# A change to a kernel

A Trainium2 kernel in raw Bass. Each change is traced through the code before it is run; then its result is given, and at the end why.

## The inputs

The reference program's inputs, by name, type and shape:

~~~text
x: float32 [64, 64, 256]
ctx_2048: float32 [64, 64, 256]
L0_attn_Wq: float32 [256, 2048]
L0_attn_Wk: float32 [256, 512]
L0_attn_Wv: float32 [256, 512]
L0_attn_Wo: float32 [2048, 256]
L0_xattn_wq: float32 [256, 2048]
L0_xattn_wk: float32 [256, 512]
L0_xattn_wv: float32 [256, 512]
L0_xattn_wo: float32 [2048, 256]
L0_xattn_wk_ctx: float32 [256, 512]
L0_xattn_wv_ctx: float32 [256, 512]
L0_xattn_q_norm_w: float32 [128]
L0_xattn_k_norm_w: float32 [128]
L0_ffn_w_gate: float32 [1024, 256]
L0_ffn_w_up: float32 [1024, 256]
L0_ffn_w_down: float32 [256, 1024]
L1_attn_q_weight: float32 [256, 256]
L1_attn_k_weight: float32 [256, 256]
L1_attn_v_weight: float32 [256, 256]
L1_attn_o_weight: float32 [256, 256]
L1_attn_q_bias: float32 [256]
L1_attn_k_bias: float32 [256]
L1_attn_v_bias: float32 [256]
L1_attn_o_bias: float32 [256]
L1_xattn_Wq: float32 [256, 256]
L1_xattn_Wk: float32 [64, 256]
L1_xattn_Wv: float32 [64, 256]
L1_xattn_Wfc: float32 [256, 256]
L1_xattn_bfc: float32 [256]
L1_ffn_input2: float32 [256, 256]
L1_ffn_scale: float32 []
L1_ffn_scale1: float32 []
~~~

## The kernel

This version passes the check below. Parts that the changes do not touch are left out, as marked.

~~~python
import concourse.bass as bass
from concourse import mybir
from contextlib import ExitStack
F32 = mybir.dt.float32
F32R = mybir.dt.float32r
BF16 = mybir.dt.bfloat16
FP8 = mybir.dt.float8e4
ALU = mybir.AluOpType
ACT = mybir.ActivationFunctionType
AX = mybir.AxisListType
D = 256
C = D // 128
S = 64
# ... lines 14 to 17 left out
def nth(turn, per_turn, k, unit=1):
    return turn * (per_turn * unit) + (k * unit + 1)
def hold(engine, passed):
    engine.sem_inc(passed, 1)
def product(pe, out, left, right, start, stop):
    pe.matmul(out, left[0], right[0], start=start, stop=False)
    pe.matmul(out, left[0], right[1], start=False, stop=False)
    return pe.matmul(out, left[1], right[0], start=False, stop=stop)
def parts(split):
    return split(0), split(1)
# ... lines 28 to 44 left out
class Shared:
    def __init__(self, nc, ctx, t, turns):
        self.nc, self.t, self.turns = nc, t, turns
        self.x = ctx.enter_context(nc.sbuf_tensor("sh_x", [128, NT, D], F32))
        self.bank = [ctx.enter_context(nc.psum_tensor(f"bank{b}", [128, 512], F32)) for b in range(8)]
        self.ident = ctx.enter_context(nc.sbuf_tensor("sh_ident", [128, 128], F32))
# ... lines 51 to 58 left out
def residual_stats(dve, sh, turn, n_tiles, y, y_ready, res_ready, stats_ready, meanvar_ready, norm_done):
    dve.wait_ge(norm_done, nth(turn, 1, 0))
    for r in range(n_tiles):
        dve.wait_ge(y_ready, nth(turn, n_tiles, r + 1))
        dve.tensor_tensor(sh.res[:, r:r + 1, :], y[r].rearrange("p (a n) -> p a n", a=1),
                          sh.x[:, bass.ds(turn * n_tiles + r, 1), :], ALU.add).then_inc(res_ready, 1)
    for r in range(n_tiles):
        dve.wait_ge(res_ready, nth(turn, n_tiles, r + 1))
        dve.bn_stats(sh.stats[:, r, :], sh.res[:, r, :]).then_inc(stats_ready, 1)
    for r in range(n_tiles):
        dve.wait_ge(stats_ready, nth(turn, n_tiles, r + 1))
        hold(dve, sh.passed_dve)
        dve.bn_aggr(sh.meanvar[:, r, :], sh.stats[:, r, :]).then_inc(meanvar_ready, 1)
def normalise(pool, sh, turn, n_tiles, meanvar_ready, norm_step, norm_done):
# ... lines 73 to 83 left out
    pool.tensor_tensor(sh.x[:, bass.ds(turn * n, n), :], sh.res[:, 0:n, :],
                       sh.shift[:, 0:n].unsqueeze(2).to_broadcast([128, n, D]), ALU.subtract).then_inc(norm_step, 1)
    pool.wait_ge(norm_step, nth(turn, 5, 5))
    pool.sem_inc(norm_done, 1)
def self_attention_block(nc, sh):
    t = sh.t
    H, G, HD = 16, 4, 128
    R = H // G
# ... lines 92 to 94 left out
    with ExitStack() as ctx:
        def sb(name, shape, dt=F32):
            return ctx.enter_context(nc.sbuf_tensor("a_" + name, shape, dt))
        def sem(name):
            s = nc.alloc_semaphore("a_" + name)
            looped.append(s)
            return s
# ... lines 102 to 108 left out
        xT = sb("xT", [128, 2, C, T2], F32R)
# ... lines 110 to 117 left out
        with nc.sbuf_tensor("a_stage", [128, 2, C * H * HD], F32) as stage:
# ... lines 119 to 125 left out
        bA, bS, bP, bO, bY = sh.bank[0:2], sh.bank[2], sh.bank[3], sh.bank[4:6], sh.bank[6:8]
# ... lines 127 to 138 left out
        x_high = sem("x_high")
        x_low = sem("x_low")
# ... lines 141 to 155 left out
        y_ready = sem("y_ready")
        res_ready, stats_ready, meanvar_ready = sem("res_ready"), sem("stats_ready"), sem("meanvar_ready")
        norm_step, norm_done = sem("norm_step"), sem("norm_done")
        block = ctx.enter_context(nc.Block())
        n_turns = sh.turns // 2
        @block.sync
        def _(sp):
# ... lines 163 to 165 left out
            sp.dma_start(xT_in[:, :, :], t["xT"][0]).then_inc(xT_loaded, 16)
            sp.dma_start(raw_q, t["L0_attn_Wq"].rearrange("(c p) n -> p c n", p=128)).then_inc(w_loaded[1], 16)
            sp.dma_start(cos[:, :], t["cosT"]).then_inc(tables_loaded, 16)
            sp.dma_start(sh.ident[:, :], t["ident"]).then_inc(tables_loaded, 16)
# ... lines 170 to 172 left out
            with sp.Fori(1, n_turns) as i:
                sp.wait_ge(x_low, nth(i - 1, 1, 1))
                sp.dma_start(xT_in[:, :, :], t["xT"][bass.ds(i, 1), :, :, :].rearrange("a p c n -> (a p) c n")).then_inc(xT_loaded, 16)
        @block.tensor
        def _(pe):
# ... lines 178 to 232 left out
            def project_out(i, g):
                pe.wait_ge(o_low, nth(i, 2 * G, 2 * g + 2))
                if g == 0:
                    pe.wait_ge(res_ready, nth(i, 2, 0))
                for r in range(2):
# ... lines 238 to 240 left out
                    if g == G - 1:
                        last.then_inc(y_ready, 1)
            def turn(now, before):
                if before is not None:
                    scores(before, 0)
                if now is not None:
                    pe.wait_ge(x_low, nth(now, 1, 1))
# ... lines 248 to 279 left out
        def _(dve):
            dve.wait_ge(tables_loaded, 32)
            for k, (folded, raw) in enumerate(((folded_k, raw_k), (folded_q, raw_q))):
                dve.wait_ge(w_loaded[k], 16)
                for c in range(C):
                    halves = raw[:, c, :].rearrange("p (h a e) -> p h a e", a=2, e=HD // 2)
                    out = folded[:, c, :].rearrange("p (h a e) -> p h a e", a=2, e=HD // 2)
                    dve.tensor_tensor(out[:, :, 0, :], halves[:, :, 0, :], halves[:, :, 1, :], ALU.subtract).then_inc(w_folded, 1)
# ... lines 288 to 291 left out
            def low_x(i):
                dve.wait_ge(x_high, nth(i, 1, 1))
                dve.tensor_tensor(xT[:, 1], xT_in[:, :, :], xT[:, 0].bitcast(F32), ALU.subtract).then_inc(x_low, 1)
# ... lines 295 to 310 left out
            def maximum(i, g):
# ... lines 312 to 315 left out
                dve.tensor_tensor(probs[:, g % 2, :].rearrange("p (a k) -> p a k", k=S), sc,
                                  mx[:, g % 2, :].unsqueeze(2).to_broadcast([128, 8, S]), ALU.subtract).then_inc(scores_used, 1)
# ... lines 318 to 323 left out
            def low_o(i, g):
                for b in range(2):
                    dve.wait_ge(o_taken, nth(i, 2 * G, 2 * g + b + 1))
                    dve.tensor_tensor(of_batch(1, g, b), bO[b][:, :].rearrange("p (r h q) -> p r h q", r=2, h=R),
                                      of_batch(0, g, b).bitcast(F32), ALU.subtract).then_inc(o_low, 1)
# ... lines 329 to 355 left out
        def _(act):
# ... lines 357 to 362 left out
            def high_x(i):
                act.wait_ge(xT_loaded, nth(i, 1, 1, 16))
                act.wait_ge(proj_ready, nth(i, 12, 0))
                act.copy(xT[:, 0], xT_in[:, :, :]).then_inc(x_high, 1)
            def take_v(i, r):
                act.wait_ge(proj_ready, nth(i, 12, 10 + r + 1))
                act.wait_ge(o_ready, nth(i, 2 * G, 0))
                act.copy(v[:, r, :], bA[r][:, :]).then_inc(proj_act, 1)
# ... lines 371 to 373 left out
            def take_pT(i, g):
                act.wait_ge(pT_ready, nth(i, G, g + 1))
                act.copy(pT[:, g % 2, :, :], bP[:, :].rearrange("p (r n) -> p r n", r=2)).then_inc(pT_taken, 1)
            def take_o(i, g):
                for b in range(2):
                    act.wait_ge(o_ready, nth(i, 2 * G, 2 * g + b + 1))
                    act.copy(of_batch(0, g, b), bO[b][:, :].rearrange("p (r h q) -> p r h q", r=2, h=R)).then_inc(o_taken, 1)
# ... lines 381 to 401 left out
        def _(pool):
# ... lines 403 to 406 left out
            with pool.Fori(0, n_turns) as i:
                for g in range(G):
                    pool.wait_ge(rs_ready, nth(i, G, g + 1))
                    pr = probs[:, g % 2, :].rearrange("p (a k) -> p a k", k=S)
                    pool.tensor_tensor(pr, pr, rs[:, g % 2, :].unsqueeze(2).to_broadcast([128, 8, S]), ALU.mult).then_inc(probs_ready, 1)
                normalise(pool, sh, i, 2, meanvar_ready, norm_step, norm_done)
def cross_attention_block(nc, sh):
    t = sh.t
    H, G, HD = 16, 4, 128
    R = H // G
# ... lines 417 to 422 left out
    with ExitStack() as ctx:
        looped = []
        def sb(name, shape, dt=F32):
            return ctx.enter_context(nc.sbuf_tensor("b_" + name, shape, dt))
        def sem(name):
            s = nc.alloc_semaphore("b_" + name)
            looped.append(s)
            return s
# ... lines 431 to 441 left out
        x_in = sb("x_in", [128, D])
        xT = sb("xT", [128, 2, C, 128], F32R)
# ... lines 444 to 447 left out
        with nc.sbuf_tensor("b_stage_q", [128, C, H * HD], F32) as stage:
# ... lines 449 to 462 left out
        with nc.sbuf_tensor("b_stage_o", [128, H, D], F32) as stage:
            full_o = stage[:, :, :]
        oT = sb("oT", [128, 2, H, 128], F32R)
        bA, bT, bS, bP, bO, bY = sh.bank[0:2], sh.bank[2:4], sh.bank[4], sh.bank[5], sh.bank[6], sh.bank[7]
# ... lines 467 to 475 left out
        x_low = sem("x_low")
        o_low = sem("o_low")
        x_in_ready = sem("x_in_ready")
# ... lines 479 to 489 left out
        turned = sem("turned")
# ... lines 491 to 502 left out
        y_ready = sem("y_ready")
        res_ready, stats_ready, meanvar_ready = sem("res_ready"), sem("stats_ready"), sem("meanvar_ready")
        norm_step, norm_done = sem("norm_step"), sem("norm_done")
# ... lines 506 to 514 left out
        def _(sp):
# ... lines 516 to 528 left out
            with sp.Fori(1, sh.turns) as i:
                sp.wait_ge(ctx_low, nth(i - 1, 1, 1))
                sp.dma_start(ctx_in[:, :, :], t["ctxT"][bass.ds(i, 1)].rearrange("a p c n -> (a p) c n")).then_inc(ctx_loaded, 16)
        @block.tensor
        def _(pe):
            pe.wait_ge(w_ready, len(pieces) - 1)
            pe.wait_ge(masks_ready, 2)
            def turn_x(i):
                pe.wait_ge(x_in_ready, nth(i, 1, 1))
# ... lines 538 to 540 left out
                last.then_inc(turned, 1)
# ... lines 542 to 549 left out
            def q_proj(i, g):
                project(i, Q + g, xT, wq[:, :, :, g * R * HD:(g + 1) * R * HD])
            def turn_unit(i, unit):
# ... lines 553 to 555 left out
                for h in range(R):
                    last = pe.transpose(bT[j % 2][:, h * 128:(h + 1) * 128], rows[:, unit, h * 128:(h + 1) * 128], sh.ident[:, :])
                last.then_inc(turned, 1)
# ... lines 559 to 568 left out
            def transpose_probs(i, g):
                pe.wait_ge(probs_ready, nth(i, G, g + 1))
                pe.wait_ge(pT_taken, nth(i, G, g))
                for j in range(4):
                    last = pe.transpose(bP[:, j * 128:(j + 1) * 128], probs[:, g % 2, j * 128:(j + 1) * 128], sh.ident[:, :])
# ... lines 574 to 582 left out
            def project_out(i, g):
                pe.wait_ge(o_low, nth(i, G, g + 1))
                if g == 0:
                    pe.wait_ge(res_ready, nth(i, 1, 0))
                for h in range(g * R, (g + 1) * R):
                    last = product(pe, bY[:, 0:D], parts(lambda a: oT[:, a, h, :]), parts(lambda a: wo[:, a, h, :]),
                                   start=(h == 0), stop=(h == H - 1))
                if g == G - 1:
                    last.then_inc(y_ready, 1)
            def turn(now, before):
                if before is not None:
                    scores(before, 0)
                if now is not None:
# ... lines 596 to 598 left out
                    pe.wait_ge(x_low, nth(now, 1, 1))
                    project(now, K, xT, wk)
# ... lines 601 to 611 left out
                if now is not None:
                    project(now, VC, ctxT, wvc)
                    project(now, V, xT, wv)
# ... lines 615 to 630 left out
            with pe.Fori(1, sh.turns) as i:
                turn(i, i - 1)
            turn(None, sh.turns - 1)
        @block.vector
        def _(dve):
# ... lines 636 to 638 left out
            for n in range(2):
                dve.tensor_tensor(rope_a[:, n, :], cos, norm_w[:, n, :], ALU.mult).then_inc(tables, 1)
                for a in range(2):
                    dve.tensor_tensor(rope_b[:, n, a * HALF:(a + 1) * HALF], sin[:, a * HALF:(a + 1) * HALF],
                                      norm_w[:, n, (1 - a) * HALF:(2 - a) * HALF], ALU.mult).then_inc(tables, 1)
            dve.wait_ge(tables, 6)
            def low_ctx(i):
                dve.wait_ge(ctx_high, nth(i, 1, 1))
                dve.tensor_tensor(ctxT[:, 1], ctx_in[:, :, :], ctxT[:, 0].bitcast(F32), ALU.subtract).then_inc(ctx_low, 1)
            def low_x(i):
                dve.wait_ge(turned_taken, nth(i, NU + 1, 1))
                dve.tensor_tensor(xT[:, 1], bT[0][:, 0:D].rearrange("p (c n) -> p c n", c=C), xT[:, 0].bitcast(F32),
                                  ALU.subtract).then_inc(x_low, 1)
            def low_o(i, g):
                dve.wait_ge(o_taken, nth(i, G, g + 1))
                heads = slice(g * R, (g + 1) * R)
                dve.tensor_tensor(oT[:, 1, heads].rearrange("p h (b q) -> p b h q", b=2),
                                  bO[:, :].rearrange("p (b h q) -> p b h q", b=2, h=R),
                                  oT[:, 0, heads].bitcast(F32).rearrange("p h (b q) -> p b h q", b=2), ALU.subtract).then_inc(o_low, 1)
            def rope(i, unit):
# ... lines 659 to 661 left out
                dve.wait_ge(turned, nth(i, NU + 1, 0))
                dve.wait_ge(normed, nth(i, NU, max(unit - 1, 0)))
                if unit == KC:
                    dve.tensor_tensor(slot.rearrange("p (h e) -> p h e", h=R), src.rearrange("p (h e) -> p h e", h=R),
                                      norm_w[:, 1, :].unsqueeze(1).to_broadcast([128, R, HD]), ALU.mult).then_inc(roped_part, 1)
                    return
                w = 1 if unit == K else 0
                dve.tensor_tensor(slot.rearrange("p (h e) -> p h e", h=R), src.rearrange("p (h e) -> p h e", h=R),
                                  rope_a[:, w, :].unsqueeze(1).to_broadcast([128, R, HD]), ALU.mult).then_inc(roped_part, 1)
                sw = swapped[:, unit % 2, :].rearrange("p (h a e) -> p h a e", a=2, e=HALF)
                sr = src.rearrange("p (h a e) -> p h a e", a=2, e=HALF)
                for a in range(2):
                    dve.tensor_tensor(sw[:, :, a, :], sr[:, :, 1 - a, :],
                                      rope_b[:, w, a * HALF:(a + 1) * HALF].unsqueeze(1).to_broadcast([128, R, HALF]),
                                      ALU.mult).then_inc(roped_part, 1)
# ... lines 677 to 683 left out
            def take_v(i, own):
                dve.wait_ge(proj_ready, nth(i, N_PROJ, VC + own + 1))
                dve.wait_ge(o_ready, nth(i, G, 0))
                for b in range(2):
                    last = dve.tensor_copy(v[own * S:(own + 1) * S, b, :], bA[(VC + own) % 2][b * S:(b + 1) * S, :])
                last.then_inc(v_taken, 1)
            def maximum(i, g):
# ... lines 691 to 694 left out
                dve.tensor_tensor(probs[:, g % 2, :].rearrange("p (a k) -> p a k", k=128), sc,
                                  mx[:, g % 2, :].unsqueeze(2).to_broadcast([128, R, 128]), ALU.subtract).then_inc(scores_used, 1)
# ... lines 697 to 702 left out
            def turn(now, before):
# ... lines 704 to 725 left out
                if before is not None:
                    residual_stats(dve, sh, before, 1, [bY[:, 0:D]], y_ready, res_ready, stats_ready, meanvar_ready, norm_done)
            turn(0, None)
            split_low(dve, pieces[-1], len(pieces) - 1, w_high, w_ready)
            with dve.Fori(1, sh.turns) as i:
                turn(i, i - 1)
            turn(None, sh.turns - 1)
        @block.scalar
        def _(act):
# ... lines 735 to 738 left out
            act.copy(causal[:, :], probs[:, 0, :]).then_inc(masks_ready, 1)
            act.copy(ident16[:, :], sh.ident[:, :]).then_inc(masks_ready, 1)
            def copy_x(i):
                act.wait_ge(turned, nth(i, NU + 1, 0))
                act.copy(x_in[:, :].rearrange("p (a n) -> p a n", a=1), sh.x[:, bass.ds(i, 1), :]).then_inc(x_in_ready, 1)
            def high_ctx(i):
                act.wait_ge(ctx_loaded, nth(i, 1, 1, 16))
                act.wait_ge(proj_ready, nth(i, N_PROJ, 0))
                act.copy(ctxT[:, 0], ctx_in[:, :, :]).then_inc(ctx_high, 1)
            def take_x(i):
                act.wait_ge(turned, nth(i, NU + 1, 1))
                act.wait_ge(proj_ready, nth(i, N_PROJ, 0))
                act.copy(xT[:, 0], bT[0][:, 0:D].rearrange("p (c n) -> p c n", c=C)).then_inc(turned_taken, 1)
            def square(i, unit):
                act.wait_ge(proj_ready, nth(i, N_PROJ, unit + 1))
                act.wait_ge(ss_ready, nth(i, NU, max(unit - 2, 0)))
                act.copy(raw[:, unit % 3, :], bA[unit % 2][:, :]).then_inc(proj_taken, 1)
# ... lines 756 to 758 left out
            def take_turned(i, unit):
                j = 1 + unit
                act.wait_ge(turned, nth(i, NU + 1, j + 1))
                act.wait_ge(scores_ready, nth(i, G, 0))
                src = bT[j % 2][:, :].rearrange("p (h b q) -> p h b q", h=R, b=2)
                if unit < Q:
                    last = act.copy(kT[:, :, :, unit, :], src)
                else:
                    last = act.copy(qT[:, unit - Q].rearrange("p b h q -> p h b q"), src)
# ... lines 768 to 771 left out
            def take_pT(i, g):
                act.wait_ge(pT_ready, nth(i, G, g + 1))
                act.copy(pT[:, g % 2].rearrange("p b (a h) q -> p a b (h q)", a=2),
                         bP[:, :].rearrange("p (a b n) -> p a b n", a=2, b=2)).then_inc(pT_taken, 1)
            def take_o(i, g):
                act.wait_ge(o_ready, nth(i, G, g + 1))
                act.copy(oT[:, 0, g * R:(g + 1) * R, :].rearrange("p h (b q) -> p b h q", b=2),
# ... lines 779 to 808 left out
            with act.Fori(1, sh.turns) as i:
                turn(i, i - 1)
            turn(None, sh.turns - 1)
        @block.gpsimd
        def _(pool):
            def norm(i, unit):
# ... lines 815 to 820 left out
                pool.tensor_scalar(rms[:, u, :], ss[:, u, :], 1.0 / HD, RMS_EPS, ALU.mult, ALU.add).then_inc(rms_step, 1)
# ... lines 822 to 827 left out
                pool.tensor_tensor(r, r, rms[:, u, :].unsqueeze(2).to_broadcast([128, R, HD]), ALU.mult).then_inc(normed, 1)
            def norm_probs(i, g):
                pool.wait_ge(rs_ready, nth(i, G, g + 1))
                pr = probs[:, g % 2, :].rearrange("p (a k) -> p a k", k=128)
                pool.tensor_tensor(pr, pr, rs[:, g % 2, :].unsqueeze(2).to_broadcast([128, R, 128]), ALU.mult).then_inc(probs_ready, 1)
            def turn(now, before):
                for n in range(NU):
                    if before is not None and n < G:
                        norm_probs(before, n)
                    if now is not None:
                        norm(now, n)
                if before is not None:
                    normalise(pool, sh, before, 1, meanvar_ready, norm_step, norm_done)
            turn(0, None)
            with pool.Fori(1, sh.turns) as i:
                turn(i, i - 1)
            turn(None, sh.turns - 1)
def gated_mlp_block(nc, sh):
    t = sh.t
    F = 1024
    J = F // 128
    with ExitStack() as ctx:
        looped = []
        def sb(name, shape, dt=F32):
            return ctx.enter_context(nc.sbuf_tensor("c_" + name, shape, dt))
        def sem(name):
            s = nc.alloc_semaphore("c_" + name)
            looped.append(s)
            return s
        full = [sb(name, [128, 2048]) for name in ("full_g", "full_u", "full_d")]
        wg = sb("wg", [128, 2, C, F], F32R)
        wu = sb("wu", [128, 2, C, F], F32R)
        wd = sb("wd", [128, 2, J, D], F32R)
# ... lines 861 to 878 stand in the diff
        h_low = sem("h_low")
# ... lines 880 to 886 stand in the diff
                turn(i, i + 1)
            turn(n_turns - 1, None)
        @block.sync
        def _(sp):
            for s in looped:
                sp.sem_inc(s, 1)
            for n, name in enumerate(("w_gateT", "w_upT", "w_downT")):
                sp.dma_start(pieces[n][2], t[name].rearrange("(c p) n -> p c n", p=128)).then_inc(w_loaded[n], 16)
        @block.tensor
# ... lines 896 to 937 stand in the diff
            gate_up(0, 1)
            pe.wait_ge(w_ready, 3)
            turns_of(pe, turn)
# ... lines 941 to 952 stand in the diff
            def turn(cur, front):
                for j in range(1, J):
                    gated(cur, j)
                    low_h(cur, j - 1)
                if front is not None:
                    low_x(front)
# ... lines 959 to 965 stand in the diff
            gated(0, 0)
            turns_of(dve, turn)
# ... lines 968 to 983 stand in the diff
                    act.wait_ge(y_ready, nth(i, 2, 0))
                act.copy(hT[:, 0, j, :], h[:, j % 2, :]).then_inc(h_high, 1)
            def turn(cur, front):
                if front is not None:
                    copy_x(front)
                for j in range(1, J):
                    gate(cur, j)
                    high_h(cur, j - 1)
                if front is not None:
                    take_x(front)
                high_h(cur, J - 1)
                if front is not None:
                    gate(front, 0)
            copy_x(0)
            take_x(0)
            for n, piece in enumerate(pieces):
                act.wait_ge(w_loaded[n], 16)
                split_high(act, piece, w_high)
            gate(0, 0)
# ... lines 1003 to 1009 stand in the diff
    def __init__(self, nc, sb, sem, sh, name, count):
        self.sh, self.count = sh, count
        self.scaled, self.halved, self.squared = (sb(f"{name}_{k}", [128, 512]) for k in ("scaled", "halved", "squared"))
        self.clamped, self.clamped_half, self.mask, self.infinite = (
            sb(f"{name}_{k}", [128, 512]) for k in ("clamped", "clamped_half", "mask", "infinite"))
        self.small8, self.large8 = sb(name + "_small8", [128, 512], FP8), sb(name + "_large8", [128, 512], FP8)
        self.q = sb(name + "_q", [128, 512], BF16)
        self.scaled_ready = sem(name + "_scaled_ready")
        self.taken = sem(name + "_taken")
        self.step = sem(name + "_step")
        self.ready = sem(name + "_ready")
    def act(self, act, i, src, scale):
        act.activation(self.scaled[:, :], src, ACT.Copy, scale=scale).then_inc(self.scaled_ready, 1)
        act.wait_ge(self.scaled_ready, self.count(i, 3, 1))
        act.activation(self.halved[:, :], self.scaled[:, :], ACT.Copy, scale=0.5).then_inc(self.scaled_ready, 1)
        act.activation(self.squared[:, :], self.scaled[:, :], ACT.Square).then_inc(self.scaled_ready, 1)
    def dve(self, dve, i, q_free=None):
        top = self.LARGE
        if q_free:
            dve.wait_ge(self.ready, self.count(i, 1, 0))
        dve.wait_ge(self.scaled_ready, self.count(i, 3, 3))
        dve.tensor_scalar(self.infinite[:, :], self.squared[:, :], self.TOO_LARGE * self.TOO_LARGE, self.HUGE,
                          ALU.is_gt, ALU.mult).then_inc(self.taken, 1)
        dve.tensor_scalar(self.mask[:, :], self.squared[:, :], top * top, None, ALU.is_gt).then_inc(self.taken, 1)
        dve.tensor_scalar(self.clamped[:, :], self.scaled[:, :], top, -top, ALU.min, ALU.max).then_inc(self.taken, 1)
# ... lines 1035 to 1041 left out
        dve.scalar_tensor_tensor(out=self.mask[:, :], in0=self.infinite[:, :], scalar=self.HUGE, in1=self.mask[:, :],
                                 op0=ALU.mult, op1=ALU.add).then_inc(self.step, 1)
        dve.wait_ge(self.step, self.count(i, 5, 2))
        hold(dve, self.sh.passed_dve)
        dve.scalar_tensor_tensor(out=self.clamped[:, :], in0=self.large8[:, :], scalar=2.0, in1=self.small8[:, :],
                                 op0=ALU.mult, op1=ALU.subtract).then_inc(self.step, 1)
        dve.wait_ge(self.step, self.count(i, 5, 4))
        hold(dve, self.sh.passed_dve)
        dve.tensor_tensor(self.clamped[:, :], self.clamped[:, :], self.mask[:, :], ALU.mult).then_inc(self.step, 1)
# ... lines 1051 to 1054 left out
        dve.tensor_tensor(self.q[:, :], self.clamped[:, :], self.small8[:, :], ALU.add).then_inc(self.ready, 1)
def fp8_matmul_block(nc, sh):
    t = sh.t
    with ExitStack() as ctx:
        looped = []
        def sb(name, shape, dt=F32):
            return ctx.enter_context(nc.sbuf_tensor("f_" + name, shape, dt))
        def once(name):
            return nc.alloc_semaphore("f_" + name)
        def sem(name):
            s = once(name)
            looped.append(s)
            return s
# ... lines 1068 to 1071 left out
        x_in = sb("x_in", [128, 2, D])
# ... lines 1073 to 1075 left out
        bT, bY = sh.bank[0], sh.bank[6:8]
# ... lines 1077 to 1079 left out
        x_in_ready, turned = sem("x_in_ready"), sem("turned")
        y_ready = sem("y_ready")
        y_scaled = sem("y_scaled")
        res_ready, stats_ready, meanvar_ready = sem("res_ready"), sem("stats_ready"), sem("meanvar_ready")
        norm_step, norm_done = sem("norm_step"), sem("norm_done")
        n_turns = sh.turns // 2
        block = ctx.enter_context(nc.Block())
        def other_turns(engine, turn):
            with engine.Fori(0, n_turns - 1) as i:
                turn(i, i + 1)
            turn(n_turns - 1, None)
        @block.sync
        def _(sp):
# ... lines 1093 to 1097 left out
            with sp.Fori(0, n_turns) as i:
                sp.wait_ge(norm_done, nth(i, 1, 1))
                sp.dma_start(t["out"].rearrange("(n p) d -> p n d", p=128)[:, bass.ds(2 * i, 2), :],
                             sh.x[:, bass.ds(2 * i, 2), :]).then_inc(written, 16)
            sp.wait_ge(written, 16 * n_turns)
        @block.tensor
        def _(pe):
            def turn(cur, front):
                if front is not None:
                    pe.wait_ge(x_in_ready, nth(front, 1, 1))
                    pe.wait_ge(qx.scaled_ready, nth(front, 3, 0))
                    for r in range(2):
                        for c in range(C):
                            last = pe.transpose(bT[:, c * 256 + r * 128:c * 256 + (r + 1) * 128],
                                                x_in[:, r, c * 128:(c + 1) * 128], sh.ident[:, :])
                    last.then_inc(turned, 1)
                if cur is not None:
                    pe.wait_ge(qx.ready, nth(cur, 1, 1))
                    pe.wait_ge(y_scaled, nth(cur, 2, 0))
                    for r in range(2):
                        for c in range(C):
                            last = pe.matmul(bY[r][:, 0:D], qx.q[:, c * 256 + r * 128:c * 256 + (r + 1) * 128],
                                             qw.q[:, c * D:(c + 1) * D], start=(c == 0), stop=(c == C - 1))
                        last.then_inc(y_ready, 1)
            turn(None, 0)
            pe.wait_ge(qw.ready, 1)
            other_turns(pe, turn)
        @block.vector
        def _(dve):
            def turn(cur, front):
                if front is not None:
                    qx.dve(dve, front, (y_ready, nth(front, 2, 0)))
                if cur is not None:
                    residual_stats(dve, sh, cur, 2, [y_sb[:, r, :] for r in range(2)], y_scaled, res_ready, stats_ready, meanvar_ready, norm_done)
# ... lines 1132 to 1136 left out
            dve.tensor_tensor(unscale[:, :], inverse[:, 0:1], inverse[:, 1:2], ALU.mult).then_inc(unscale_step, 1)
            other_turns(dve, turn)
        @block.scalar
        def _(act):
            def turn(cur, front):
                if front is not None:
                    act.wait_ge(turned, nth(front, 1, 0))
                    act.copy(x_in[:, :, :], sh.x[:, bass.ds(front * 2, 2), :]).then_inc(x_in_ready, 1)
                    act.wait_ge(turned, nth(front, 1, 1))
                    act.wait_ge(qx.taken, nth(front, 4, 0))
                    qx.act(act, front, bT[:, :], scales[:, 0:1])
                if cur is not None:
                    act.wait_ge(res_ready, nth(cur, 2, 0))
                    for r in range(2):
                        act.wait_ge(y_ready, nth(cur, 2, r + 1))
                        act.activation(y_sb[:, r, :], bY[r][:, 0:D], ACT.Copy, scale=unscale[:, 0:1]).then_inc(y_scaled, 1)
# ... lines 1153 to 1159 left out
        def _(pool):
            with pool.Fori(0, n_turns) as i:
                normalise(pool, sh, i, 2, meanvar_ready, norm_step, norm_done)
# ... lines 1163 to 1168 left out
        if all(a is not None for a in args):
            step(*args)
    return maybe
class NarrowHeads:
# ... lines 1173 to 1177 left out
    def __init__(self, nc, sh, ctx, prefix, k_split):
        self.nc, self.sh, self.k_split = nc, sh, k_split
        self.looped = []
        def sb(name, shape, dt=F32):
            return ctx.enter_context(nc.sbuf_tensor(prefix + name, shape, dt))
        def sem(name):
            s = nc.alloc_semaphore(prefix + name)
            self.looped.append(s)
            return s
        self.sb, self.sem = sb, sem
        self.bA, self.bS, self.bP, self.bO, self.bX = sh.bank[0:2], sh.bank[2:4], sh.bank[4], sh.bank[5:7], sh.bank[7]
        self.x_in = sb("x_in", [128, 2, D])
# ... lines 1190 to 1205 left out
        self.x_in_ready = sem("x_in_ready")
# ... lines 1207 to 1225 left out
        self.y_ready = sem("y_ready")
        self.y_read = sem("y_read")
        self.res_ready, self.stats_ready, self.meanvar_ready = sem("res_ready"), sem("stats_ready"), sem("meanvar_ready")
        self.norm_step, self.norm_done = sem("norm_step"), sem("norm_done")
# ... lines 1230 to 1232 left out
    def take_selections(self, act):
        act.wait_ge(self.sel_loaded, 32)
        act.copy(self.sel_q[:, :, :].rearrange("p a n -> p (a n)"), self.sel_stage[:, 0]).then_inc(self.sel_ready, 1)
        act.copy(self.sel_k[:, :], self.sel_stage[:, 1]).then_inc(self.sel_ready, 1)
# ... lines 1237 to 1246 left out
    def turn_rows(self, pe, rows, turned):
        for r in range(2):
            for c in range(C):
                last = pe.transpose(self.bX[:, c * 256 + r * 128:c * 256 + (r + 1) * 128],
                                    rows[:, r, c * 128:(c + 1) * 128], self.sh.ident[:, :])
        last.then_inc(turned, 1)
    def stack_q(self, pe, i, u):
# ... lines 1254 to 1256 left out
        for gg in range(2):
            g = 2 * u + gg
            o = self.bA[n % 2][:, gg * 256:(gg + 1) * 256]
# ... lines 1260 to 1263 left out
    def stack_k(self, pe, i, u):
# ... lines 1265 to 1268 left out
        for gg in range(2):
            g = 2 * u + gg
            o = self.bA[n % 2][:, gg * 256:(gg + 1) * 256]
# ... lines 1272 to 1285 left out
    def turn_probs(self, pe, i, s):
        pe.wait_ge(self.exp_ready, nth(i, self.UNITS, s + 1))
        pe.wait_ge(self.pT_taken, nth(i, self.UNITS, s))
        for j in range(4):
            last = pe.transpose(self.bP[:, j * 128:(j + 1) * 128], self.probs[:, s % 4, j * 128:(j + 1) * 128], self.sh.ident[:, :])
# ... lines 1291 to 1300 left out
    def turn_pe(self, pe, cur, back, front, after, context_ready, project_qk, project_v, project_out):
        S, PT, PV = (of_turn(lambda i, s, f=f: f(pe, i, s)) for f in (self.scores, self.turn_probs, self.weigh))
# ... lines 1303 to 1321 left out
        if back is not None:
            pe.wait_ge(self.ctx_taken, nth(back, 1, 1))
            project_out(back).then_inc(self.y_ready, 1)
# ... lines 1325 to 1336 left out
    def turn_x(self, pe, i, cur, back):
        pe.wait_ge(self.x_in_ready, nth(i, 1, 1))
# ... lines 1339 to 1344 left out
    def softmax_start(self, dve, i, s):
# ... lines 1346 to 1349 left out
        dve.tensor_tensor(self.probs[:, s % 4, :].rearrange("p (a k) -> p a k", k=S), sc,
                          self.mx[:, s % 2, :].unsqueeze(2).to_broadcast([128, 8, S]), ALU.subtract).then_inc(self.scores_used, 1)
# ... lines 1352 to 1375 left out
    def take_k_stack(self, engine, i, u, heads, taken):
# ... lines 1377 to 1381 left out
        for h in heads:
            p = slice(32 * h, 32 * h + 32)
            copy = engine.copy if engine is self.nc.scalar else engine.tensor_copy
# ... lines 1385 to 1389 left out
    def take_pT(self, act, i, s):
        act.wait_ge(self.pT_ready, nth(i, self.UNITS, s + 1))
        act.copy(self.pT[:, s % 2, :, :], self.bP[:, :].rearrange("p (j n) -> p j n", j=4)).then_inc(self.pT_taken, 1)
# ... lines 1393 to 1407 left out
    def copy_x(self, act, i):
        act.wait_ge(self.x_turned, nth(i, 1, 0))
        act.copy(self.x_in[:, :, :], self.sh.x[:, bass.ds(i * 2, 2), :]).then_inc(self.x_in_ready, 1)
    def take_turned(self, act, i, turned, dst, taken):
        act.wait_ge(turned, nth(i, 1, 1))
        act.copy(dst[:, :, :], self.bX[:, :].rearrange("p (c n) -> p c n", c=C)).then_inc(taken, 1)
# ... lines 1414 to 1442 left out
def low_part(dve, lo, full, hi, sem):
    dve.tensor_tensor(lo, full, hi.bitcast(F32), ALU.subtract).then_inc(sem, 1)
def add_y_bias(dve, att, i, y_sb, bias):
    dve.wait_ge(att.y_ready, nth(i, 1, 1))
    dve.wait_ge(att.res_ready, nth(i, 2, 0))
# ... lines 1448 to 1452 left out
def grouped_cross_attention_block(nc, sh):
    t = sh.t
    with ExitStack() as ctx:
        att = NarrowHeads(nc, sh, ctx, "e_", lambda g: [(att.sel_k[:, g * 128:(g + 1) * 128], k_split[:, :])])
        sb, sem = att.sb, att.sem
# ... lines 1458 to 1462 left out
        xT = sb("xT", [128, C, 256])
# ... lines 1464 to 1475 left out
        n_turns = sh.turns // 2
        @block.sync
        def _(sp):
# ... lines 1479 to 1484 left out
            with sp.Fori(0, n_turns) as i:
                sp.wait_ge(att.v_ready, nth(i, 1, 0))
                for r in range(2):
                    sp.dma_start(cT[:, :, r * 128:(r + 1) * 128],
                                 t["ctxT"][bass.ds(2 * i + r, 1)].rearrange("a p c n -> (a p) c n")).then_inc(c_loaded, 16)
# ... lines 1490 to 1544 left out
        def _(act):
            att.take_selections(act)
            def take_projections(i):
                act.wait_ge(att.a_ready, nth(i, att.N_A, 1))
                act.wait_ge(att.q_split, nth(i, 2, 0))
                act.copy(k_full[:, :], att.bA[0][0:64, 0:256]).then_inc(full_ready, 1)
                act.copy(k_hi[:, :], att.bA[0][0:64, 0:256]).then_inc(hi_ready, 1)
                act.wait_ge(full_ready, nth(i, 2, 1))
                act.wait_ge(hi_ready, nth(i, 3, 1))
                act.copy(k_split[0:64, :], k_hi[:, :].bitcast(F32)).then_inc(hi_ready, 1)
                act.sem_inc(att.a_taken, 1)
                act.wait_ge(att.a_ready, nth(i, att.N_A, 2))
                act.copy(q_full[:, :, :], att.bA[1][:, :].rearrange("p (c n) -> p c n", c=C)).then_inc(full_ready, 1)
                act.wait_ge(full_ready, nth(i, 2, 2))
                act.sem_inc(att.a_taken, 1)
                act.copy(att.q_hi[:, :, :], q_full[:, :, :]).then_inc(hi_ready, 1)
            def take_ctx(i):
                act.wait_ge(att.y_ready, nth(i, 1, 0))
# ... lines 1563 to 1574 left out
class ChunkQuantiser:
    M = 8
    STEPS = 17
    def __init__(self, att, prefix):
        sb, sem = att.sb, att.sem
# ... lines 1580 to 1592 left out
        self.ready = sem(prefix + "ready")
# ... lines 1594 to 1618 left out
    def scale_and_round(self, dve, i, powers, rounded, free):
# ... lines 1620 to 1656 left out
        dve.tensor_tensor(self.result[:, :, :].rearrange("p c (m r) -> p (c m) r", r=CHUNK),
                          c.rearrange("p c (m r) -> p (c m) r", r=CHUNK),
                          self.scale[:, :].unsqueeze(2).to_broadcast([128, C * self.M, CHUNK]), ALU.mult).then_inc(self.ready, 1)
    def pool(self, pool, i):
        pool.wait_ge(self.step, nth(i, self.STEPS, 8))
        hold(pool, self.passed)
        pool.partition_all_reduce(self.tmax_all[:, :], self.tmax[:, :], 128, bass.bass_isa.ReduceOp.max).then_inc(self.tmax_ready, 1)
        pool.tensor_copy(self.spread[:, :, :].rearrange("p c (m r) -> p (c m) r", r=CHUNK),
                         self.bias[:, :].unsqueeze(2).to_broadcast([128, C * self.M, CHUNK])).then_inc(self.spread_ready, 1)
def quantised_attention_block(nc, sh):
    t = sh.t
    with ExitStack() as ctx:
# ... lines 1669 to 1671 left out
        sb, sem = att.sb, att.sem
# ... lines 1673 to 1681 left out
        xT = sb("xT", [128, C, 256])
# ... lines 1683 to 1698 left out
        n_turns = sh.turns // 2
# ... lines 1700 to 1715 left out
        def _(pe):
# ... lines 1717 to 1747 left out
            def project_qk(i):
                pe.wait_ge(qx.spread_ready, nth(i, 1, 1))
                pe.wait_ge(qx.ready, nth(i, 1, 1))
# ... lines 1751 to 1755 left out
            def project_out(i):
                pe.wait_ge(qc.spread_ready, nth(i, 1, 1))
                pe.wait_ge(qc.ready, nth(i, 1, 1))
# ... lines 1759 to 1763 left out
        def _(dve):
# ... lines 1765 to 1771 left out
            dve.tensor_scalar(w_max[:, :], w_max[:, :], 1.0 / Q_MAX, 1e-9, ALU.mult, ALU.max).then_inc(w_step, 1)
# ... lines 1773 to 1775 left out
            dve.tensor_tensor(ints, rows, spread(w_inv[:, :]), ALU.mult).then_inc(w_step, 1)
# ... lines 1777 to 1779 left out
            dve.tensor_tensor(ints, ints, spread(w_max[:, :]), ALU.mult).then_inc(w_step, 1)
# ... lines 1781 to 1864 left out
def program(nc, t, turns=NT):
    with ExitStack() as ctx:
        sh = Shared(nc, ctx, t, turns)
# ... lines 1868 to 1928 left out
~~~

## The check

Each version is built for the chip and then run in the instruction-level simulator with its race detector on. The run must end, and the outputs must be finite and agree with the reference within bounds. A version can fail by a data race, a semaphore race, a deadlock, NaN or inf, wrong values, a read of memory that it has not written, or a refusal by the build. The simulator fills memory that was never written with NaN and refuses most reads of bytes that still belong to an earlier tile.

## Change 1, to the kernel above

~~~diff
--- before.py
+++ after.py
@@ -861,18 +861,21 @@
         pieces = (to_split(wg, full[0][:, :].rearrange("p (c n) -> p c n", c=C), 1)
                   + to_split(wu, full[1][:, :].rearrange("p (c n) -> p c n", c=C), 1)
                   + to_split(wd, full[2][:, :].rearrange("p (j n) -> p j n", j=J), 1))
-        x_in = sb("x_in", [128, 2, D])
-        xT = sb("xT", [128, 2, C, 256], F32R)
-        silu = sb("silu", [128, 2, 256])
-        h = sb("h", [128, 2, 256])
-        hT = sb("hT", [128, 2, J, 256], F32R)
-        bA, bT, bY = sh.bank[0:3], sh.bank[3], sh.bank[6:8]
+        N = 512
+        NR = N // 128
+        x_in = sb("x_in", [128, NR, D])
+        xT = sb("xT", [128, 2, C, N], F32R)
+        silu = sb("silu", [128, 2, N])
+        h = sb("h", [128, 2, N])
+        hT = sb("hT", [128, 2, J, N], F32R)
+        bG, bU, bT = sh.bank[0:2], sh.bank[2:4], sh.bank[4:6]
+        bY = [sh.bank[6 + r // 2][:, r % 2 * D:(r % 2 + 1) * D] for r in range(NR)]
         w_loaded = [nc.alloc_semaphore(f"c_w_loaded{n}") for n in range(3)]
         w_high = nc.alloc_semaphore("c_w_high")
         w_ready = nc.alloc_semaphore("c_w_ready")
         x_in_ready, turned = sem("x_in_ready"), sem("turned")
         x_high, x_low = sem("x_high"), sem("x_low")
-        gu_ready = sem("gu_ready")
+        g_ready, u_ready = sem("g_ready"), sem("u_ready")
         silu_ready = sem("silu_ready")
         h_ready = sem("h_ready")
         h_high = sem("h_high")
@@ -880,7 +883,7 @@
         y_ready = sem("y_ready")
         res_ready, stats_ready, meanvar_ready = sem("res_ready"), sem("stats_ready"), sem("meanvar_ready")
         norm_step, norm_done = sem("norm_step"), sem("norm_done")
-        n_turns = sh.turns // 2
+        n_turns = sh.turns // NR
         block = ctx.enter_context(nc.Block())
         def turns_of(engine, turn):
             with engine.Fori(0, n_turns - 1) as i:
@@ -896,42 +899,41 @@
         def _(pe):
             def turn_x(i):
                 pe.wait_ge(x_in_ready, nth(i, 1, 1))
-                pe.wait_ge(x_low, nth(i, 1, 0))
-                for r in range(2):
+                pe.wait_ge(x_low, nth(i, C, 0))
+                for c in range(C):
+                    for r in range(NR):
+                        last = pe.transpose(bT[c][:, r * 128:(r + 1) * 128], x_in[:, r, c * 128:(c + 1) * 128], sh.ident[:, :])
+                    last.then_inc(turned, 1)
+            def gate_up(i, j):
+                pe.wait_ge(h_ready, nth(i, J, max(j - 1, 0)))
+                if j == 0:
+                    pe.wait_ge(x_low, nth(i, C, C))
+                for w, bank, ready in ((wg, bG, g_ready), (wu, bU, u_ready)):
                     for c in range(C):
-                        last = pe.transpose(bT[:, c * 256 + r * 128:c * 256 + (r + 1) * 128],
-                                            x_in[:, r, c * 128:(c + 1) * 128], sh.ident[:, :])
-                last.then_inc(turned, 1)
-            def gate_up(i, j):
-                pe.wait_ge(h_ready, nth(i, J, max(j - 2, 0)))
-                if j == 0:
-                    pe.wait_ge(x_low, nth(i, 1, 1))
-                for k, w in ((0, wg), (1, wu)):
-                    for c in range(C):
-                        last = product(pe, bA[j % 3][:, k * 256:(k + 1) * 256], parts(lambda a: w[:, a, c, j * 128:(j + 1) * 128]),
+                        last = product(pe, bank[j % 2][:, :], parts(lambda a: w[:, a, c, j * 128:(j + 1) * 128]),
                                        parts(lambda a: xT[:, a, c, :]), start=(c == 0), stop=(c == C - 1))
-                last.then_inc(gu_ready, 1)
+                    last.then_inc(ready, 1)
             def down(i, j):
                 pe.wait_ge(h_low, nth(i, J, j + 1))
                 if j == 0:
-                    pe.wait_ge(res_ready, nth(i, 2, 0))
-                for r in range(2):
-                    last = product(pe, bY[r][:, 0:D], parts(lambda a: hT[:, a, j, r * 128:(r + 1) * 128]), parts(lambda a: wd[:, a, j, :]),
-                                   start=(j == 0), stop=(j == J - 1))
-                    if j == J - 1:
-                        last.then_inc(y_ready, 1)
+                    pe.wait_ge(res_ready, nth(i, NR, 0))
+                for r in range(NR):
+                    last = product(pe, bY[r], parts(lambda a: hT[:, a, j, r * 128:(r + 1) * 128]), parts(lambda a: wd[:, a, j, :]),
+                                   start=(j == 0 and r % 2 == 0), stop=(j == J - 1 and r % 2 == 1))
+                    if j == J - 1 and r % 2 == 1:
+                        last.then_inc(y_ready, 2)
             def turn(cur, front):
                 for j in range(J - 2):
                     gate_up(cur, j + 2)
                     down(cur, j)
                     if j == 2 and front is not None:
                         turn_x(front)
+                if front is not None:
+                    gate_up(front, 0)
                 down(cur, J - 2)
                 if front is not None:
-                    gate_up(front, 0)
+                    gate_up(front, 1)
                 down(cur, J - 1)
-                if front is not None:
-                    gate_up(front, 1)
             turn_x(0)
             pe.wait_ge(w_ready, 2)
             gate_up(0, 0)
@@ -941,12 +943,14 @@
         @block.vector
         def _(dve):
             def low_x(i):
-                dve.wait_ge(x_high, nth(i, 1, 1))
-                dve.tensor_tensor(xT[:, 1], bT[:, :].rearrange("p (c n) -> p c n", c=C), xT[:, 0].bitcast(F32), ALU.subtract).then_inc(x_low, 1)
+                for c in range(C):
+                    dve.wait_ge(x_high, nth(i, C, c + 1))
+                    dve.tensor_tensor(xT[:, 1, c], bT[c][:, :], xT[:, 0, c].bitcast(F32), ALU.subtract).then_inc(x_low, 1)
             def gated(i, j):
                 dve.wait_ge(silu_ready, nth(i, J, j + 1))
+                dve.wait_ge(u_ready, nth(i, J, j + 1))
                 dve.wait_ge(h_low, nth(i, J, max(j - 1, 0)))
-                dve.tensor_tensor(h[:, j % 2, :], silu[:, j % 2, :], bA[j % 3][:, 256:512], ALU.mult).then_inc(h_ready, 1)
+                dve.tensor_tensor(h[:, j % 2, :], silu[:, j % 2, :], bU[j % 2][:, :], ALU.mult).then_inc(h_ready, 1)
             def low_h(i, j):
                 dve.wait_ge(h_high, nth(i, J, j + 1))
                 dve.tensor_tensor(hT[:, 1, j, :], h[:, j % 2, :], hT[:, 0, j, :].bitcast(F32), ALU.subtract).then_inc(h_low, 1)
@@ -959,7 +963,8 @@
                 low_h(cur, J - 1)
                 if front is not None:
                     gated(front, 0)
-                residual_stats(dve, sh, cur, 2, [b[:, 0:D] for b in bY], y_ready, res_ready, stats_ready, meanvar_ready, norm_done)
+                for k in range(NR // 2):
+                    residual_stats(dve, sh, cur * (NR // 2) + k, 2, bY[2 * k:2 * k + 2], y_ready, res_ready, stats_ready, meanvar_ready, norm_done)
             low_x(0)
             for n, piece in enumerate(pieces):
                 split_low(dve, piece, n, w_high, w_ready)
@@ -968,16 +973,17 @@
         @block.scalar
         def _(act):
             def copy_x(i):
-                act.wait_ge(turned, nth(i, 1, 0))
-                act.copy(x_in[:, :, :], sh.x[:, bass.ds(i * 2, 2), :]).then_inc(x_in_ready, 1)
+                act.wait_ge(turned, nth(i, C, 0))
+                act.copy(x_in[:, :, :], sh.x[:, bass.ds(i * NR, NR), :]).then_inc(x_in_ready, 1)
             def take_x(i):
-                act.wait_ge(turned, nth(i, 1, 1))
-                act.wait_ge(gu_ready, nth(i, J, 0))
-                act.copy(xT[:, 0], bT[:, :].rearrange("p (c n) -> p c n", c=C)).then_inc(x_high, 1)
+                act.wait_ge(u_ready, nth(i, J, 0))
+                for c in range(C):
+                    act.wait_ge(turned, nth(i, C, c + 1))
+                    act.copy(xT[:, 0, c], bT[c][:, :]).then_inc(x_high, 1)
             def gate(i, j):
-                act.wait_ge(gu_ready, nth(i, J, j + 1))
+                act.wait_ge(g_ready, nth(i, J, j + 1))
                 act.wait_ge(h_ready, nth(i, J, max(j - 1, 0)))
-                act.activation(silu[:, j % 2, :], bA[j % 3][:, 0:256], ACT.Silu).then_inc(silu_ready, 1)
+                act.activation(silu[:, j % 2, :], bG[j % 2][:, :], ACT.Silu).then_inc(silu_ready, 1)
             def high_h(i, j):
                 act.wait_ge(h_ready, nth(i, J, j + 1))
                 if j == 0:
@@ -1003,7 +1009,7 @@
             turns_of(act, turn)
         @block.gpsimd
         def _(pool):
-            with pool.Fori(0, n_turns) as i:
+            with pool.Fori(0, n_turns * NR // 2) as i:
                 normalise(pool, sh, i, 2, meanvar_ready, norm_step, norm_done)
 class Fp8Quantiser:
     LARGE, TOO_LARGE, HUGE = 240.0, 464.0, 3e38
~~~

### Trace

1. The hunks, in order.
   - Buffers: N=512 and NR=4. `x_in`, `xT`, `silu`, `h` and `hT` double. `bG` is banks 0-1, `bU` is 2-3, `bT` is 4-5, and `bY` is four half-bank slices of banks 6-7.
   - Semaphores: `gu_ready` becomes `g_ready` and `u_ready`. `n_turns = sh.turns // NR`.
   - PE: `turn_x`, `gate_up` and `down` get new loops, waits and flags. `y_ready` rises by 2, twice a turn. `gate_up(front, 0)` and `gate_up(front, 1)` move earlier.
   - DVE: `low_x` per chunk, `gated` with a `u_ready` wait, and `residual_stats` twice per turn.
   - ACT: `copy_x`, `take_x` and `gate`.
   - Pool: trip count `n_turns * NR // 2`.

2. Shapes and space. `xT[:, a, c, :]` is 512 columns and `bank[j % 2][:, :]` is one 2 KiB bank, which is the limit for one matmul. `bY[1]` is columns 256:512 of bank 6. The block's large buffers come to 24 KiB for `full`, 48 KiB for weights, 4+8+4+4 KiB, and 32 KiB for `hT`, or 124 KiB. Shared buffers depend on NT, whose line is left out, so no total is formed; growth is 26 KiB. Divisibility of `sh.turns` by 4 also rests on that unseen line.

3. Does the shared bank in `down` lose a sum? At j=0, r=0 has `start=True` on the first matmul of the product, and this clears the bits of bank 6. The r=1 product has no start, so its first matmul finds clear bits on columns 256:512 and overwrites; the next two add. At j=1..7 nobody starts. The Trainium skill's PSUM page gives exactly this idiom for disjoint columns: `first_mm` only on the first matmul issued there. r=2 and r=3 repeat it in bank 7. The r=0 group never gets `stop`; the same page says `last_mm` has no observable effect on hardware. Sums are right.

4. `gate_up` bank reuse. j=2 writes `bG[0]` and `bU[0]` and waits for `h_ready` at nth(i,8,1), so `gated(i, 0)` is done, and that waited for `silu_ready`, so the ACT read of `bG[0]` is done too. j=7 waits for count 6, covering `gated(i, 5)`. For the next turn j=0 and j=1 both wait for nth(front,8,0), covering all eight. PE writes `bU` while ACT reads `bG`, but those are different banks. Closed.

5. `xT` and `bT`. `take_x(front)` waits for `u_ready` at 8·front+1. The u increment comes after the g products in each `gate_up`, so all reads of `xT` for cur are complete. `turned` gets C=2 per turn and the waits are 2i+2 and 2i+3. `low_x` waits 2i+2 and 2i+3 on `x_high`. `gate_up(front, 0)` waits for `x_low` at 2·front+3, both chunks. `turn_x(front)` waits for 2·front+1, meaning the previous `low_x` finished both banks. ACT on `bT[1]` with DVE on `bT[0]` is two banks; on one bank `x_high` orders them. `copy_x` waits for both chunks of the previous turn before it rewrites `x_in`. First trip: every looped semaphore begins at 1 by `sp.sem_inc(s, 1)`, so nth(0,·,0)=1 passes.

6. `y_ready`. The increments take it 1→3→5 in turn 0. `residual_stats` gets turn 2cur+k with 2 tiles. At cur=0, k=0 waits 2 and 3, met by 3, after both halves of bank 6 are finished. k=1 waits 4 and 5, met by 5. At cur=1 the waits are 6,7 and 8,9 against 7 and 9. DVE reads bank 6 while PE may still write bank 7, a different bank. `down(front, 0)` waits for `res_ready` at 4·front+1, which is four adds per turn.

7. One wait was not altered: `high_h` at j=0 still has `act.wait_ge(y_ready, nth(i, 2, 0))`, now 2i+1 where the full previous turn is 4i+1. Can ACT overwrite `hT` that PE still reads? At i=1 the wait is 3, reached while the r=2 and r=3 products of `down(0, 7)` are outstanding. At i=2 it is 5, reached a whole turn early, so this line protects nothing by then.

8. Other orders on `hT`. `high_h(front, j)` waits for `h_ready` of `gated(front, j)`, which waited for `u_ready` of `gate_up(front, j)`. On PE, `gate_up(front, 0)` follows `down(cur, 5)`, so slot 0, read by `down(cur, 0)`, is free. `gate_up(front, 1)` follows `down(cur, 6)`, so slot 1 is free. `gate_up(front, 2)` and later follow `down(cur, 7)`, so slots 2 to 7 are free. The Trainium skill's tensor page says MATMULs complete in program order, and each increment sits on a matmul. `low_h` writes the other half after `h_high`, so it inherits the same order. The weakened wait is harmless.

9. `silu` and `h` slots. `gate(i, j)` waits for `h_ready` at j-1, so silu slot j-2 was read. `gated(i, j)` waits for `h_low` at j-1, and `low_h` followed `h_high`, so both readers of the h slot are done. At j=0 and 1 each wait covers the whole previous turn.

10. Does the moved `gate_up(front, 0)` close a cycle? It waits for `h_ready` of `gated(cur, 7)`, which needs `low_h(cur, 5)`, and for `low_x(front)`, which follows `low_h(cur, 6)`. Those need `high_h(cur, 6)` and `take_x(front)`, neither of which needs `down(cur, 6)`. `turn_x(front)` was issued at j=2. `down(cur, 7)` needs `low_h(cur, 7)`, issued by DVE before `gated(front, 0)`. `residual_stats` follows, and its second call waits for `norm_done` from Pool, which depends only on `meanvar_ready`. `gate_up(front, 2)` needs only `gated(front, 0)`, issued before the residual. The last turn skips the front parts. No cycle.

11. Residual buffers and Pool. The k=1 call waits for `norm_done` at 2cur+2, so `sh.res`, `stats` and `meanvar` are free. Pool runs n_turns·4//2 trips of 2 tiles, matching the DVE calls. Tiles 4cur+2k+r are written for cur while `copy_x` reads tiles 4front onward, which are disjoint.

12. `last.then_inc(y_ready, 2)` puts an increment of 2 on a matmul. The Trainium skill's overview says compute semaphores increment by 1. Whether the builder enforces that cannot be read from the printed lines; arithmetically the jump meets every wait with one writer. It remains as the main doubt.

13. Weighing. The riskiest access is the ACT write of `hT` after the stale `y_ready` count, closed by the `u_ready` wait in `gated` and the PE order. The sums in the shared `bY` banks close by the start flags. A pass is expected, with a residual chance of a build refusal over the increment of 2.

Verdict before the run: it passes the check (chance of passing: 80 in 100).

### Result

The version passed the check.

## Why change 1 passed

A near version failed with a data race:

~~~text
PsumBankConflict: PSUM bank conflict (core 0): DVE READ(bank6) and the earlier PE WRITE(bank6) both use PSUM bank 6, partitions 0-31, and nothing orders them: the earlier instruction is PE instruction #10210 and engine DVE is only synchronized with PE instructions through #10207.
Prior Instruction I-3174 :  PE Matmult out=[dt.float32@bank6_set+256:[[512, 128], [1, 256]]] in=[dt.float32r@c_wd_set+1792:[[4096, 128], [1, 256]], dt.float32r@c_hT_set+7808:[[8192, 128], [1, 128]]] start_tensor_calc=False stop_tensor_calc=True tile_size=(128, 128) tile_position=(0, 0)  update:S[c_y_ready]++1
[cut]
~~~

From that version to this one:

~~~diff
--- before.py
+++ after.py
@@ -921,6 +921,6 @@
                     last = product(pe, bY[r], parts(lambda a: hT[:, a, j, r * 128:(r + 1) * 128]), parts(lambda a: wd[:, a, j, :]),
                                    start=(j == 0 and r % 2 == 0), stop=(j == J - 1 and r % 2 == 1))
-                    if j == J - 1:
-                        last.then_inc(y_ready, 1)
+                    if j == J - 1 and r % 2 == 1:
+                        last.then_inc(y_ready, 2)
             def turn(cur, front):
                 for j in range(J - 2):
~~~

The tightest place is `bY`: rows r=0 and r=1 now share bank 6, and r=2 and r=3 share bank 7. `residual_stats` waits `nth(turn, 2, r + 1)` before each add, so its r=0 add may read bank 6 once the first of its two counts arrives. In the near version each r raised `y_ready` by 1, so that read could start while the r=1 product was still writing columns 256:512.

The message names this pair. PE #10210 writes `bank6_set+256`; its `c_hT_set+7808` is 4096 + 7·512 + 128, that is a=1, j=7, r=1. DVE is synchronized only through #10207. With three matmuls to a `product`, that fits the last one of r=0.

Here `if j == J - 1 and r % 2 == 1` with `then_inc(y_ready, 2)` raises nothing until the second half is finished. In turn 0 the count goes 1, 3, 5: waits 2 and 3 open after bank 6, waits 4 and 5 after bank 7. The rule is in the message and in the Trainium skill's PSUM page: guard by bank and quadrant, disjoint columns included. The earlier kernel could raise 1 per r because each r had its own bank, `bY[r]`. Sums survive because only `r % 2 == 0` starts at j=0.

The trace in hindsight. Step 6 decided it: waits 2 and 3 are "met by 3, after both halves of bank 6 are finished", which is what the near version lacked. Step 3 closed the start flags.

Step 10 has one loosely worded phrase, true as to the other engines in the printed lines: Pool's `norm_done` "depends only on `meanvar_ready`". The printed code also has `pool.wait_ge(norm_step, nth(turn, 5, 5))`; `norm_step` is raised by Pool itself in the printed line, so no cycle follows.

Steps 2, 10 and 11 lean partly on left-out lines: NT, the turn count and most of `normalise`. The pass settles the space and divisibility doubts for this build, and shows that the build and simulator accept the increment of 2 in step 12. On a chip that increment is not run; the Trainium skill's overview says compute semaphores increment by 1.

To carry over. When a change packs two matmul outputs into one PSUM bank and the same quadrants, check that the semaphore that releases the reader of the first half rises only after the last write to the second half, or that something else orders that read and those writes, even though the columns are disjoint.
